# More output tiles of the first three MLP layers take the 512-column wide matmul path

A Trainium2 kernel in raw Bass, reviewed for correctness before it was run.

## The reference

~~~python
import numpy as np
import jax
import jax.numpy as jnp
def _softmax(x, axis=-1):
    return jax.nn.softmax(x, axis=axis)
def _gelu(x):
    return jax.nn.gelu(x, approximate=True)
def _silu(x):
    return jax.nn.silu(x)
def _sigmoid(x):
    return jax.nn.sigmoid(x)
def _layernorm(x, axis=-1, eps=1e-05):
    m = jnp.mean(x, axis=axis, keepdims=True)
    v = jnp.var(x, axis=axis, keepdims=True)
    return (x - m) / jnp.sqrt(v + eps)
def _scatter_add(tgt, idx, src, axis=0):
    return tgt.at[idx].add(src)
def _segment_sum(src, seg, n):
    return jax.ops.segment_sum(src, seg, n)
kernel_name = 'mk_rec_standalone_d1_rec_r8_69cc1f'
def setup_inputs(seed: int=0):
    np.random.seed(seed)
    _w = jnp.asarray
    def _rec_inputs():
        import jax
        import jax.numpy as jnp
        _rk = jax.random.key(seed)
        r_bottom_output = -0.000185639 + 0.999941 * jax.random.normal(jax.random.fold_in(_rk, 1), (2048, 27, 128), jnp.float32)
        r_bottom_mlp_output = -1.39393e-06 + 0.999914 * jax.random.normal(jax.random.fold_in(_rk, 2), (2048, 128), jnp.float32)
        return (r_bottom_output, r_bottom_mlp_output)
    r_bottom_output, r_bottom_mlp_output = _rec_inputs()
    def _L0_rec_setup():
        import jax, jax.numpy as jnp
        import numpy as np
        B, F, D = (4096, 27, 128)
        NUM_PAIRS = F * (F - 1) // 2
        NUM_INTER = D + NUM_PAIRS + 1
        MLP_SIZES = [1024, 1024, 512, 256]
        OUT_DIM = 1
        _TRIL_I, _TRIL_J = np.tril_indices(F, -1)
        def _interact(bottom_output, bottom_mlp_output):
            dots = jnp.einsum('bfd,bgd->bfg', bottom_output, bottom_output)
            pairs = dots[:, _TRIL_I, _TRIL_J]
            pad = jnp.zeros((bottom_mlp_output.shape[0], 1), bottom_mlp_output.dtype)
            return jnp.concatenate([bottom_mlp_output, pairs, pad], axis=1)
        key = jax.random.key(seed)
        ks = jax.random.split(key, 16)
        inp = {'bottom_output': jax.random.normal(ks[0], (B, F, D), jnp.float32), 'bottom_mlp_output': jax.random.normal(ks[1], (B, D), jnp.float32)}
        dims = [NUM_INTER] + MLP_SIZES
        k = 2
        for li in range(len(MLP_SIZES)):
            fan_in, fan_out = (dims[li], dims[li + 1])
            w = jax.random.normal(ks[k], (fan_out, fan_in), jnp.float32) / np.sqrt(fan_in)
            if li == 0:
                w = w.at[:, -1].set(0.0)
            inp[f'w{li}'] = w
            inp[f'b{li}'] = jnp.zeros((fan_out,), jnp.float32)
            k += 1
        inp['w_out'] = jax.random.normal(ks[k], (OUT_DIM, MLP_SIZES[-1]), jnp.float32) / np.sqrt(MLP_SIZES[-1])
        inp['b_out'] = jnp.zeros((OUT_DIM,), jnp.float32)
        return inp
    _L0_rec_all = _L0_rec_setup()
    _L0_rec_in = {k: v for k, v in _L0_rec_all.items() if k in ('w0', 'b0', 'w1', 'b1', 'w2', 'b2', 'w3', 'b3', 'w_out', 'b_out')}
    del _L0_rec_all
    return {'r_bottom_output': r_bottom_output, 'r_bottom_mlp_output': r_bottom_mlp_output, 'L0_rec_w0': _L0_rec_in['w0'], 'L0_rec_b0': _L0_rec_in['b0'], 'L0_rec_w1': _L0_rec_in['w1'], 'L0_rec_b1': _L0_rec_in['b1'], 'L0_rec_w2': _L0_rec_in['w2'], 'L0_rec_b2': _L0_rec_in['b2'], 'L0_rec_w3': _L0_rec_in['w3'], 'L0_rec_b3': _L0_rec_in['b3'], 'L0_rec_w_out': _L0_rec_in['w_out'], 'L0_rec_b_out': _L0_rec_in['b_out']}
def reference(r_bottom_output, r_bottom_mlp_output, L0_rec_w0, L0_rec_b0, L0_rec_w1, L0_rec_b1, L0_rec_w2, L0_rec_b2, L0_rec_w3, L0_rec_b3, L0_rec_w_out, L0_rec_b_out):
    import jax
    import jax.numpy as jnp
    def _L0_rec_ref(bottom_output, bottom_mlp_output, w0, b0, w1, b1, w2, b2, w3, b3, w_out, b_out):
        import jax, jax.numpy as jnp
        import numpy as np
        B, F, D = (4096, 27, 128)
        NUM_PAIRS = F * (F - 1) // 2
        NUM_INTER = D + NUM_PAIRS + 1
        MLP_SIZES = [1024, 1024, 512, 256]
        OUT_DIM = 1
        _TRIL_I, _TRIL_J = np.tril_indices(F, -1)
        def _interact(bottom_output, bottom_mlp_output):
            dots = jnp.einsum('bfd,bgd->bfg', bottom_output, bottom_output)
            pairs = dots[:, _TRIL_I, _TRIL_J]
            pad = jnp.zeros((bottom_mlp_output.shape[0], 1), bottom_mlp_output.dtype)
            return jnp.concatenate([bottom_mlp_output, pairs, pad], axis=1)
        x = _interact(bottom_output, bottom_mlp_output)
        for w, b in ((w0, b0), (w1, b1), (w2, b2), (w3, b3)):
            x = jax.nn.relu(x @ w.T + b)
        return x @ w_out.T + b_out
    y = _L0_rec_ref(r_bottom_output, r_bottom_mlp_output, L0_rec_w0, L0_rec_b0, L0_rec_w1, L0_rec_b1, L0_rec_w2, L0_rec_b2, L0_rec_w3, L0_rec_b3, L0_rec_w_out, L0_rec_b_out)
    return y
_drawn_inputs = setup_inputs
def setup_inputs(seed=0):
    import zlib
    import numpy as np
    out = dict(_drawn_inputs(seed))
    spreads = {'L0_rec_b0': (0.0, 0.8),
     'L0_rec_b1': (0.0, 0.8),
     'L0_rec_b2': (0.0, 0.761),
     'L0_rec_b3': (0.0, 0.678)}
    factors = {}
    for name, (base, spread) in spreads.items():
        noise = np.random.default_rng([zlib.crc32(name.encode()), seed]).standard_normal(out[name].shape)
        drawn = base * np.exp(spread * noise) if base else spread * noise
        out[name] = jnp.asarray(drawn.astype(out[name].dtype))
    for name, factor in factors.items():
        out[name] = (out[name] * factor).astype(out[name].dtype)
    return out
~~~

## The kernel before

This version passed the check below.

~~~python
from contextlib import ExitStack
import concourse.bass as bass
from concourse import mybir
F32 = mybir.dt.float32
F32R = mybir.dt.float32r
ALU = mybir.AluOpType
ACT = mybir.ActivationFunctionType
BATCH, FEATS, DIM = 2048, 27, 128
PAIRS = FEATS * (FEATS - 1) // 2
LAYERS = [(DIM + PAIRS + 1, 1024), (1024, 1024), (1024, 512), (512, 256)]
P = 128
CHUNK = 256
CHUNKS = BATCH // CHUNK
GROUP = 4
RUN = CHUNK // GROUP
GROUP_ROWS = GROUP * FEATS
QUAD = 32
UNIT_GROUPS = 4
UNIT_COLS = UNIT_GROUPS * GROUP_ROWS
UNITS = RUN // UNIT_GROUPS
ROWS_RING = 4
K_TILES = [-(-k // P) for k, _ in LAYERS]
M_TILES = [m // P for _, m in LAYERS]
TILE0 = [sum(K_TILES[j] * M_TILES[j] for j in range(n)) for n in range(5)]
W0_GROUPS = TILE0[1] // 4
W_GROUPS = TILE0[4] // 4 + 1
W0_ALL, SMALL, W1_ALL = list(range(W0_GROUPS)), [W0_GROUPS], list(range(9, 25))
W2_ALL, W3_ALL = list(range(25, 33)), list(range(33, 35))
ORDER = W0_ALL + SMALL + W1_ALL + W2_ALL + W3_ALL
BEFORE_CHUNK, LATE_WEIGHTS = ORDER.index(W1_ALL[0]), ORDER.index(W2_ALL[0])
HIGH, LOW, ALL = (0, 1), (2,), (0, 1, 2)
FIRST_SLOT = [sum(M_TILES[:n]) for n in range(4)]
SLOTS = sum(M_TILES)
LAST_LAYER = [(0, 0, 3, HIGH), (1, 0, 3, HIGH), (0, 3, 4, HIGH), (1, 3, 4, HIGH), (0, 0, 4, LOW), (1, 0, 4, LOW)]
ACC_RING, GRAM_RING, TURN_RING = 3, 4, 2
XT_RING, XT_LAG = 8, 2
assert ACC_RING + 1 + GRAM_RING == 8
RING_OF = [n % 3 for n in range(SLOTS - 1)] + [1]
HOOK, FIRST_HOOK, UNITS_A_HOOK, HOOKS_A_BURST = 36, 6, 2, 2
W1_EARLY, FIRST_UNIT, LATE_HOOK = 7, 6, 22
AHEAD, AHEAD_HOOK = 2, 48
AHEAD_UNITS = AHEAD * UNITS_A_HOOK
FULL_ROWS = 112
EARLY_SLOTS, SHORT_LAG = 8, 2
WIDE = [(0, m) for m in range(1, 6)] + [(1, m) for m in range(1, 6)] + [(2, 1)]
FULL_RING = 4
OUT_HOOK, EARLY_TILES = 1, 4
def groups_for(layer, m):
    first = ORDER.index([W0_ALL, W1_ALL, W2_ALL, W3_ALL][layer][0])
    return first + (m + 1) * K_TILES[layer] // 4
def slot_before(slot, first):
    def bank(of):
        return ACC_RING if first and of == ACC_RING else RING_OF[of % SLOTS]
    for of in range(slot - 1, -1 if first else slot - 1 - SLOTS, -1):
        if bank(of) == bank(slot):
            return of
    return None
def slot_of(layer, m):
    return FIRST_SLOT[layer] + m
PIECES = [(0, 9, 14, 0), (9, 4, 14, P), (13, 5, 13, P + 56), (18, 8, 13, 2 * P)]
PIECES_OF = [sum(q // P == t for _, _, _, q in PIECES) for t in range(3)]
BAND = [(q + i * nk, nk) for f, nf, nk, q in PIECES for i in range(nf)]
PAD_ROW, TILE_ROWS = 2 * P + 8 * 13, [9 * 14, 4 * 14 + 5 * 13, 8 * 13 + 1]
assert sum(nk for _, nk in BAND) == PAIRS and len(BAND) == FEATS - 1
def band_of_rows():
    out = []
    for a in range(1, FEATS):
        place = []
        for b in range(a):
            flat = min(x for x in (b * FEATS + a, a * FEATS + b) if 1 <= x % (FEATS + 1) <= BAND[x // (FEATS + 1)][1])
            place.append(BAND[flat // (FEATS + 1)][0] + flat % (FEATS + 1) - 1)
        b = 0
        while b < a:
            n = 1
            while b + n < a and place[b + n] - place[b + n - 1] == (place[b + 1] - place[b]) > 0:
                n += 1
            out.append((a * (a - 1) // 2 + b, n, place[b], place[b + 1] - place[b] if n > 1 else 1))
            b += n
    return out
ROW_RUNS = band_of_rows()
assert len({q + i * d for _, n, q, d in ROW_RUNS for i in range(n)}) == PAIRS
def unit_steps(n, ahead):
    steps = []
    for i in range(UNITS_A_HOOK):
        if n < UNITS // UNITS_A_HOOK:
            steps.append(("raw", ahead, n * UNITS_A_HOOK + i))
    if n and n % HOOKS_A_BURST == 0:
        for u in range((n - HOOKS_A_BURST) * UNITS_A_HOOK, n * UNITS_A_HOOK):
            steps.append(("gram", ahead, u))
    return steps
UNIT_HOOKS = UNITS // UNITS_A_HOOK + 1
def first_steps():
    steps = []
    for u in range(UNITS + XT_LAG):
        if u < UNITS:
            steps.append(("turn", u))
        if 1 <= u <= SHORT_LAG:
            steps.append(("early", u - 1))
        elif u >= XT_LAG + SHORT_LAG:
            steps.append(("early", u - XT_LAG))
    steps += [("spill",), ("mlp",)] + [("weights", n) for n in range(BEFORE_CHUNK)]
    return steps + [("gather",)]
def first_hooks():
    places = [FIRST_UNIT + 5 * i for i in range(UNIT_HOOKS)]
    hooks = [[] for _ in range(3 * sum(K_TILES[n] * M_TILES[n] for n in range(3)) // FIRST_HOOK)]
    for n in range(BEFORE_CHUNK + W1_EARLY, LATE_WEIGHTS):
        hooks[n - BEFORE_CHUNK - W1_EARLY].append(("weights", n))
    for u, place in enumerate(places):
        hooks[place] += unit_steps(u, 1)
    for n in range(LATE_WEIGHTS, W_GROUPS):
        hooks[LATE_HOOK + 3 * (n - LATE_WEIGHTS)].append(("weights", n))
    assert places[-1] < AHEAD_HOOK
    for n in range(AHEAD):
        hooks[AHEAD_HOOK + 6 * n] += unit_steps(n, 2)
    return hooks
def hooks_of(now, ahead):
    hooks = [unit_steps(n, 1) for n in range(AHEAD, UNIT_HOOKS)] if now else []
    if ahead:
        hooks += [[] for _ in range(len(hooks), 3 * TILE0[2] // HOOK)] + [unit_steps(n, 2) for n in range(AHEAD)]
    return hooks
def chunk_steps(now, ahead, first):
    steps, done = [], 0
    hooks = first_hooks() if first else hooks_of(now, ahead)
    every = FIRST_HOOK if first else HOOK
    hooks.reverse()
    def products(layer, m, k, k1, parts):
        nonlocal done
        while k < k1:
            n = k1 - k
            n = max(1, min(n, (every - done % every) // len(parts)))
            steps.append(("mm", layer, m, k, k + n, parts))
            k += n
            done += len(parts) * n
            passed = done % every < len(parts) * n
            if passed and hooks:
                steps.extend(hooks.pop())
            if passed and done // every == OUT_HOOK:
                steps.append(("out",))
    if first:
        steps += [("mm", 0, m, 0, 1, ALL) for m in range(EARLY_TILES)]
        steps += [("weights", BEFORE_CHUNK + n) for n in range(W1_EARLY)] + [("pairs", 0)]
    for layer in range(3):
        for m in range(M_TILES[layer]):
            if (layer, m) == (2, 2) and now:
                steps.append(("mlp",))
            k = 1 if first and layer == 0 and m < EARLY_TILES else 0
            for parts in (HIGH, LOW) if m == 0 else (ALL,):
                products(layer, m, k, K_TILES[layer], parts)
    assert not any(hooks)
    if now:
        steps.append(("pairs", 1))
    steps += [("mm", 3) + piece for piece in LAST_LAYER]
    return steps
def steps_of(c):
    fixed = isinstance(c, int)
    return chunk_steps(not (fixed and c == CHUNKS - 1), not (fixed and c >= CHUNKS - 2), fixed and c == 0)
def dlrm_program(nc, x, x_mlp, w0, b0, w1, b1, w2, b2, w3, b3, w_out, b_out, y):
    weights = [w0, w1, w2, w3]
    biases = [b0, b1, b2, b3]
    with ExitStack() as ctx:
        def sb(name, shape, dt=F32):
            return ctx.enter_context(nc.sbuf_tensor(name, shape, dt))
        def sem(name):
            return ctx.enter_context(nc.semaphore(name))
        def shared(*specs):
            with ExitStack() as inner:
                return [inner.enter_context(nc.sbuf_tensor(n, s, F32)) for n, s in specs]
        w_hi = sb("w_hi", [P, TILE0[4] * P], F32R)
        w_raw, = shared(("w_raw", [P, TILE0[4] * P]))
        w_lo = sb("w_lo", [P, TILE0[4] * P], F32R)
        x0 = sb("x0", [P, 4, 2, CHUNK], F32R)
        pairs = sb("pairs", [P, 3, CHUNK])
        h_full = sb("h_full", [P, FULL_RING, CHUNK])
        stage_pairs, = shared(("stage_pairs", [P, 8, PAIRS + 1]))
        _, weighted = shared(("weighted_gap", [P, 5 * 2 * CHUNK]), ("weighted", [P, CHUNK]))
        h_a = sb("h_a", [P, 8, 2, CHUNK], F32R)
        early_rows, = shared(("early_rows", [P, EARLY_SLOTS, UNIT_GROUPS, DIM]))
        h_b = sb("h_b", [P, 8, 2, CHUNK], F32R)
        rows = sb("rows", [P, ROWS_RING, UNIT_GROUPS, DIM])
        mlp_rows = sb("mlp_rows", [P, 2, P])
        xt = sb("xt", [P, XT_RING, UNIT_GROUPS, GROUP * QUAD])
        grams = sb("grams", [P, FEATS, RUN])
        ident = sb("ident", [P, P])
        stage_small, = shared(("stage_small", [24, P]))
        y_row = sb("y_row", [1, CHUNK])
        small_t = sb("small_t", [P, 24])
        ones = sb("ones", [P, 1], F32R)
        bout = sb("bout", [1, 1])
        acc = ctx.enter_context(nc.psum_tensor("acc", [P, ACC_RING, 512], F32))
        side_ps = ctx.enter_context(nc.psum_tensor("side_ps", [P, 512], F32))
        gram_ps = ctx.enter_context(nc.psum_tensor("gram_ps", [P, GRAM_RING, 512], F32))
        small_loaded = sem("small_loaded")
        w0_pairs_loaded = sem("w0_pairs_loaded")
        w0_in_order = sem("w0_in_order")
        w0_dense_loaded = sem("w0_dense_loaded")
        w1_loaded = [sem(f"w1_loaded{i}") for i in range(4)]
        w2_loaded = [sem(f"w2_loaded{i}") for i in range(2)]
        w3_loaded = sem("w3_loaded")
        early_loaded = [sem(f"early_loaded{i}") for i in range(UNITS)]
        rows_loaded = [sem(f"rows_loaded{i}") for i in range(ROWS_RING)]
        mlp_loaded = sem("mlp_loaded")
        ident_ready = sem("ident_ready")
        pairs_zeroed = sem("pairs_zeroed")
        xt_zeroed = sem("xt_zeroed")
        w_turned = sem("w_turned")
        w_hi_done = sem("w_hi_done")
        w_done = sem("w_done")
        turned = sem("turned")
        xt_done = sem("xt_done")
        gram_done = sem("gram_done")
        grams_done = sem("grams_done")
        spilled = sem("spilled")
        gathered = [sem(f"gathered{t}") for t in range(3)]
        pairs_hi_done = sem("pairs_hi_done")
        pairs_done = sem("pairs_done")
        filled = sem("filled")
        drained = sem("drained")
        low_moved = sem("low_moved")
        halves_added = sem("halves_added")
        high_done = sem("high_done")
        split_done = sem("split_done")
        mlp_turned = sem("mlp_turned")
        mlp_hi_done = sem("mlp_hi_done")
        mlp_done = sem("mlp_done")
        weighed = sem("weighed")
        summed_hi_done = sem("summed_hi_done")
        summed_done = sem("summed_done")
        out_filled = sem("out_filled")
        out_drained = sem("out_drained")
        y_stored = sem("y_stored")
        step_n, step_u, step_c = FEATS * DIM, UNIT_GROUPS * GROUP * FEATS * DIM, CHUNK * FEATS * DIM
        full_dims = [[DIM, FULL_ROWS], [GROUP * step_n, UNIT_GROUPS], [1, DIM]]
        x_full = bass.AP(x.tensor, 0, [[step_c, CHUNKS - 1], [step_u, UNITS]] + full_dims)
        block_dims = [[FEATS * DIM, UNIT_GROUPS * GROUP], [1, QUAD]]
        x_blocks = [bass.AP(x.tensor, QUAD * q, [[step_c, CHUNKS], [step_u, UNITS], [DIM, QUAD]] + block_dims)
                    for q in range(DIM // QUAD)]
        mlp_view = x_mlp.rearrange("(c t p) d -> c p t d", t=2, p=P)
        y_view = y.rearrange("(c n) o -> c o n", n=CHUNK)
        blocks = nc.dram_tensor("blocks", (QUAD, FEATS, CHUNK), F32).ap()
        def split_count(c, slot):
            return c * FIRST_SLOT[3] + slot + 1
        def wide_count(c, layer, m):
            return (c - 1) * len(WIDE) + WIDE.index((layer, m)) + 1
        def slot_count(c, slot):
            return c * SLOTS + slot + 1
        def acc_slot(c, slot):
            if isinstance(c, int) and c == 0 and slot == ACC_RING:
                return side_ps[:, :]
            return acc[:, RING_OF[slot], :]
        def is_wide(c, layer, m):
            return (layer, m) in WIDE and not (isinstance(c, int) and c == 0)
        def turned_bank(u):
            return side_ps if u % TURN_RING else acc[:, ACC_RING - 1]
        mlp_bank = side_ps[:, 0:CHUNK]
        out_bank = side_ps[0:1, CHUNK:]
        def in_tile(layer, k):
            src = x0 if layer == 0 else h_b if layer == 2 else h_a
            return src[:, k]
        def weight(part, layer, m, k):
            t = TILE0[layer] + m * K_TILES[layer] + k
            return part[:, t * P:(t + 1) * P]
        def weight_bank(n):
            return gram_ps[:, n % GRAM_RING, :] if n < LATE_WEIGHTS else side_ps[:, :]
        def raw_rows(n):
            k = 512 if n == 0 else LAYERS[n][0]
            return w_raw[:, TILE0[n] * P:TILE0[n + 1] * P].rearrange("p (m k) -> p m k", k=k)
        def samples(u):
            return xt[:, u % XT_RING].rearrange("p j (s f) -> p j s f", s=GROUP)[:, :, :, 0:FEATS]
        def gram_found(u):
            return gram_ps[:, u % GRAM_RING, 0:P].rearrange("p (j f) -> p j f", f=QUAD)[:, :, 0:FEATS]
        def gram_place(u):
            return grams[:, :, u * UNIT_GROUPS:(u + 1) * UNIT_GROUPS].rearrange("p g j -> p j g")
        def turned_cols(u):
            return turned_bank(u)[:, 0:UNIT_COLS].rearrange("p (j s f) -> p j s f", s=GROUP, f=FEATS)
        def spill_quad(engine, s):
            engine.dma_start(blocks[:, :, s * RUN:(s + 1) * RUN], grams[QUAD * s:QUAD * (s + 1)]).then_inc(spilled, 16)
        def gather_piece(engine, f, nf, nk, q):
            src = bass.AP(blocks.tensor, ((FEATS + 1) * f + 1) * CHUNK, [[(FEATS + 1) * CHUNK, nf], [CHUNK, nk], [1, CHUNK]])
            engine.dma_start(pairs[q % P:q % P + nf * nk, q // P], src).then_inc(gathered[q // P], 16)
        def early_rows_of(u):
            if u < EARLY_SLOTS:
                return early_rows[:, u]
            u -= EARLY_SLOTS
            return rows[:, u] if u < ROWS_RING else early_rows[:, u - ROWS_RING]
        def tile_of_group(g):
            return 4 * (g if g < W0_GROUPS else g - 1)
        def cols(ap):
            return ap.rearrange("p (s i) -> p s i", s=GROUP)
        def by_sample(ap):
            return ap.rearrange("p (i s) -> p s i", s=GROUP)
        block = ctx.enter_context(nc.Block())
        @block.sync
        def _(sp):
            def load_early(u):
                if u >= EARLY_SLOTS + ROWS_RING:
                    sp.wait_ge(turned, u - EARLY_SLOTS - ROWS_RING + 1)
                sp.dma_start(early_rows_of(u)[0:FULL_ROWS], x_full[0, u]).then_inc(early_loaded[u], 16)
            def load_rows(d, u):
                if isinstance(d, int) and d == 1 and u < ROWS_RING:
                    sp.wait_ge(turned, EARLY_SLOTS + u + 1)
                else:
                    sp.wait_ge(xt_done, d * UNITS + u + 1 - ROWS_RING)
                r = u % ROWS_RING
                for q in range(DIM // QUAD):
                    dst = rows[QUAD * q:QUAD * (q + 1), r].rearrange("p j (a i) -> p (j a) i", i=QUAD)
                    if isinstance(d, int) and d == CHUNKS - 1:
                        n = FEATS if u == UNITS - 1 else QUAD
                        src = bass.AP(x.tensor, d * step_c + u * step_u + QUAD * q, [[DIM, n]] + block_dims)
                        sp.dma_start(dst[0:n], src).then_inc(rows_loaded[r], 16)
                    else:
                        sp.dma_start(dst, x_blocks[q][d, u]).then_inc(rows_loaded[r], 16)
            def load_weights(layer, w, m0, m1, loaded):
                sp.dma_start(raw_rows(layer)[:, m0:m1, :],
                             w.rearrange("(m p) k -> p m k", p=P)[:, m0:m1, :]).then_inc(loaded, 16)
            def spill(d, quads=range(GROUP)):
                sp.wait_ge(grams_done, d * UNITS + UNITS)
                for s in quads:
                    spill_quad(sp, s)
            def gather(d, pieces=PIECES):
                sp.wait_ge(spilled, (d + 1) * GROUP * 16)
                if isinstance(d, int) and d == 0:
                    sp.wait_ge(pairs_zeroed, 1)
                for piece in pieces:
                    gather_piece(sp, *piece)
            def load_mlp(d):
                sp.dma_start(mlp_rows[:, :, :], mlp_view[d]).then_inc(mlp_loaded, 16)
            def store_y(c):
                sp.wait_ge(out_drained, c + 1)
                sp.dma_start(y_view[c], y_row[:, :]).then_inc(y_stored, 16)
            def chunk(c):
                sp.wait_ge(mlp_turned, c + 1)
                load_mlp(c + 1)
                start = isinstance(c, int) and c == 0
                for u in range(ROWS_RING if start else ROWS_RING + AHEAD_UNITS, UNITS):
                    load_rows(c + 1, u)
                    if u == UNITS - 4 and not start:
                        store_y(c - 1)
                more = not (isinstance(c, int) and c == CHUNKS - 2)
                if more:
                    for u in range(ROWS_RING):
                        load_rows(c + 2, u)
                spill(c + 1)
                gather(c + 1)
                if more:
                    for u in range(ROWS_RING, ROWS_RING + AHEAD_UNITS):
                        load_rows(c + 2, u)
            w0_rows = w0.rearrange("(m p) k -> p m k", p=P)
            for u in range(9):
                load_early(u)
            sp.dma_start(stage_pairs[:, :, :], w0_rows[:, :, DIM:]).then_inc(w0_pairs_loaded, 16)
            for u in range(9, UNITS):
                load_early(u)
            sp.dma_start(raw_rows(0)[:, :, 0:DIM], w0_rows[:, :, 0:DIM]).then_inc(w0_dense_loaded, 16)
            load_mlp(0)
            r = 0
            for b, m in zip(biases + [w_out], M_TILES + [2]):
                src = b.rearrange("o (m p) -> (o m) p", p=P) if b is w_out else b.rearrange("(m p) -> m p", p=P)
                sp.dma_start(stage_small[r:r + m, :], src).then_inc(small_loaded, 16)
                r += m
            sp.dma_start(bout[:, :], b_out.rearrange("(o n) -> o n", o=1)).then_inc(small_loaded, 16)
            for i in range(3):
                load_weights(1, w1, 2 * i, 2 * i + 2, w1_loaded[i])
            spill(0, (0, 1))
            gather(0, PIECES[0::2])
            load_weights(1, w1, 6, 8, w1_loaded[3])
            for u in range(ROWS_RING):
                load_rows(1, u)
            for i in range(2):
                load_weights(2, w2, 2 * i, 2 * i + 2, w2_loaded[i])
            load_weights(3, w3, 0, 2, w3_loaded)
            chunk(0)
            with sp.Fori(1, CHUNKS - 2) as c:
                chunk(c)
            chunk(CHUNKS - 2)
            store_y(CHUNKS - 2)
            store_y(CHUNKS - 1)
            sp.wait_ge(y_stored, 16 * CHUNKS)
        @block.gpsimd
        def _(pool):
            nc.gpsimd.memset(ident[:], 0.0).then_inc(ident_ready, 1)
            pool.wait_ge(ident_ready, 1)
            nc.gpsimd.affine_select(out=ident[:], in_=ident[:], compare_op=ALU.not_equal, fill=1.0, base=0,
                                    pattern=[[-1, P]], channel_multiplier=1).then_inc(ident_ready, 1)
            nc.gpsimd.memset(pairs[:], 0.0).then_inc(pairs_zeroed, 1)
            for t, n in enumerate(TILE_ROWS):
                nc.gpsimd.memset(raw_rows(0)[:, :, DIM + t * P + n:DIM + (t + 1) * P], 0.0)
            pool.wait_ge(w0_pairs_loaded, 16)
            ordered = raw_rows(0)[:, :, DIM:]
            for col, n, q, step in ROW_RUNS:
                nc.gpsimd.tensor_copy(ordered[:, :, q:q + (n - 1) * step + 1:step], stage_pairs[:, :, col:col + n])
            nc.gpsimd.tensor_copy(ordered[:, :, PAD_ROW:PAD_ROW + 1], stage_pairs[:, :, PAIRS:]).then_inc(w0_in_order, 1)
            def split_low(c, layer, m):
                slot, h = slot_of(layer, m), h_b if layer == 1 else h_a
                pool.wait_ge(high_done, split_count(c, slot))
                nc.gpsimd.tensor_tensor(h[:, m, 1, :], h_full[:, slot % FULL_RING, :], h[:, m, 0, :].bitcast(F32),
                                        ALU.subtract).then_inc(split_done, 1)
            def chunk(c):
                for step in steps_of(c):
                    if step[0] == "mm":
                        _, layer, m, _, k1, parts = step
                        if k1 == K_TILES[layer] and 2 in parts and layer < 3:
                            split_low(c, layer, m)
            chunk(0)
            with pool.Fori(1, CHUNKS - 2) as c:
                chunk(c)
            chunk(CHUNKS - 2)
            chunk(CHUNKS - 1)
        @block.tensor
        def _(pe):
            def turn_weights(n):
                g, bank, ring = ORDER[n], weight_bank(n), GRAM_RING
                if n < ring:
                    pe.wait_ge(grams_done, UNITS + 1 - ring + n)
                elif ring <= n < LATE_WEIGHTS:
                    pe.wait_ge(w_done, n + 1 - ring)
                else:
                    pe.wait_ge(w_done, n)
                    pe.wait_ge(drained, slot_count(0, ACC_RING))
                if g == W0_GROUPS:
                    pe.wait_ge(small_loaded, 6 * 16)
                    last = nc.tensor.transpose(bank[:, 0:24], stage_small[0:24, :], ident[0:24, 0:24])
                    last.then_inc(w_turned, 1)
                    return
                if g < W0_GROUPS:
                    layer, m, part = 0, g, 0
                    if g == 0:
                        pe.wait_ge(w0_in_order, 1)
                        pe.wait_ge(w0_dense_loaded, 16)
                else:
                    row, part = (g - W0_GROUPS - 1) // 2, (g - W0_GROUPS - 1) % 2
                    if row < 8:
                        layer, m, loaded = 1, row, w1_loaded[row // 2]
                    elif row < 12:
                        layer, m, loaded = 2, row - 8, w2_loaded[(row - 8) // 2]
                    else:
                        layer, m, part, loaded = 3, g - W3_ALL[0], 0, w3_loaded
                    if part == 0:
                        pe.wait_ge(loaded, 16)
                src = raw_rows(layer)[:, m, :]
                for k in range(4):
                    at = (4 * part + k) * P
                    last = nc.tensor.transpose(bank[:, k * P:(k + 1) * P], src[:, at:at + P], ident[:])
                last.then_inc(w_turned, 1)
            def turn_rows(u, src):
                for j in range(UNIT_GROUPS):
                    last = nc.tensor.transpose(turned_bank(u)[:, j * GROUP_ROWS:(j + 1) * GROUP_ROWS],
                                               src[0:GROUP_ROWS, j, :], ident[0:GROUP_ROWS, 0:GROUP_ROWS])
                last.then_inc(turned, 1)
            def turn_early(u):
                pe.wait_ge(early_loaded[u], 16)
                if u >= TURN_RING:
                    pe.wait_ge(xt_done, u + 1 - TURN_RING)
                turn_rows(u, early_rows_of(u))
            def gram(d, u):
                pe.wait_ge(xt_done, d * UNITS + u + 1)
                if isinstance(d, int) and d == 0 and u == 0:
                    pe.wait_ge(xt_zeroed, 1)
                if isinstance(d, int) and d == 1 and u < GRAM_RING:
                    if u == 0:
                        pe.wait_ge(w_done, LATE_WEIGHTS)
                elif not (isinstance(d, int) and d == 0 and u < GRAM_RING):
                    pe.wait_ge(grams_done, d * UNITS + u + 1 - GRAM_RING)
                for j in range(UNIT_GROUPS):
                    for s in range(GROUP):
                        at = slice(QUAD * s, QUAD * (s + 1))
                        last = nc.tensor.matmul(gram_found(u)[at, j], xt[:, u % XT_RING, j, at], samples(u)[:, j, s],
                                                start=True, stop=True, tile_position=(0, QUAD * s))
                last.then_inc(gram_done, 1)
            def turn_mlp(d):
                pe.wait_ge(mlp_loaded, (d + 1) * 16)
                if isinstance(d, int) and d == 0:
                    pe.wait_ge(xt_done, UNITS)
                else:
                    pe.wait_ge(mlp_done, d)
                if isinstance(d, int) and d == 1:
                    pe.wait_ge(w_done, W_GROUPS)
                for t in range(2):
                    last = nc.tensor.transpose(mlp_bank[:, t * P:(t + 1) * P], mlp_rows[:, t, :], ident[:])
                last.then_inc(mlp_turned, 1)
            def products(c, layer, m, k0, k1, parts):
                slot = slot_of(layer, m)
                if k0 == 0 and 0 in parts:
                    if isinstance(c, int) and c == 0:
                        pe.wait_ge(w_done, W0_GROUPS if layer == 0 and m >= 4 else groups_for(layer, m))
                    of = slot_before(slot, isinstance(c, int) and c == 0)
                    if of is not None:
                        pe.wait_ge(drained, slot_count(c, of))
                for k in range(k0, k1):
                    if layer == 0 and m == 0:
                        if k == 0:
                            pe.wait_ge(mlp_done, c + 1)
                        else:
                            pe.wait_ge(pairs_done if 2 in parts else pairs_hi_done, c * 3 + k)
                    if layer > 0 and m == 0:
                        pe.wait_ge(split_done if 2 in parts else high_done, split_count(c, slot_of(layer - 1, k)))
                    found, src, ends = acc_slot(c, slot), in_tile(layer, k), k == K_TILES[layer] - 1
                    if is_wide(c, layer, m):
                        nc.tensor.matmul(found, weight(w_hi, layer, m, k), src.rearrange("p h n -> p (h n)"),
                                         start=(k == 0), stop=False)
                        last = nc.tensor.matmul(found[:, 0:CHUNK], weight(w_lo, layer, m, k), src[:, 0, :],
                                                start=False, stop=ends)
                    else:
                        for n in parts:
                            wp, xp = ((w_hi, 0), (w_lo, 0), (w_hi, 1))[n]
                            last = nc.tensor.matmul(found[:, 0:CHUNK], weight(wp, layer, m, k), src[:, xp, :],
                                                    start=(k == 0 and n == 0), stop=(ends and n == 2))
                if k1 == K_TILES[layer] and 2 in parts:
                    last.then_inc(filled, 1)
            def out_row(c):
                if not (isinstance(c, int) and c == 0):
                    pe.wait_ge(out_drained, c)
                if isinstance(c, int) and c == CHUNKS - 1:
                    for m in range(2):
                        pe.wait_ge(drained, slot_count(c, slot_of(3, m)))
                        last = nc.tensor.matmul(out_bank, small_t[:, SLOTS + m:SLOTS + m + 1], h_full[:, m, :],
                                                start=(m == 0), stop=(m == 1))
                    last.then_inc(out_filled, 1)
                    return
                pe.wait_ge(summed_done, c + 1)
                for part in range(2):
                    last = nc.tensor.matmul(out_bank, ones[:], h_a[:, 4, part, :], start=(part == 0), stop=(part == 1))
                last.then_inc(out_filled, 1)
            def chunk(c):
                for step in steps_of(c):
                    if step[0] == "mm":
                        products(c, *step[1:])
                    elif step[0] == "gram":
                        gram(c + step[1], step[2])
                    elif step[0] == "weights":
                        turn_weights(step[1])
                    elif step[0] == "out" and not (isinstance(c, int) and c == 0):
                        out_row(c - 1)
                    elif step[0] == "mlp":
                        turn_mlp(c + 1)
            pe.wait_ge(ident_ready, 2)
            for step in first_steps():
                if step[0] == "turn":
                    turn_early(step[1])
                elif step[0] == "early":
                    gram(0, step[1])
                elif step[0] == "weights":
                    turn_weights(step[1])
                elif step[0] == "mlp":
                    turn_mlp(0)
            for c in range(CHUNKS):
                chunk(c)
            out_row(CHUNKS - 1)
        @block.scalar
        def _(act):
            def weights_hi(n):
                g, bank = ORDER[n], weight_bank(n)
                act.wait_ge(w_turned, n + 1)
                t = tile_of_group(g)
                if g == W0_GROUPS:
                    last = nc.scalar.activation(small_t[:], bank[:, 0:24], ACT.Copy)
                else:
                    last = nc.scalar.activation(w_hi[:, t * P:(t + 4) * P], bank, ACT.Copy)
                last.then_inc(w_hi_done, 1)
            def early_copy(u):
                act.wait_ge(turned, u + 1)
                if u >= XT_RING:
                    act.wait_ge(gram_done, u + 1 - XT_RING)
                nc.scalar.activation(samples(u), turned_cols(u), ACT.Copy).then_inc(xt_done, 1)
            def move_gram(d, u):
                act.wait_ge(gram_done, d * UNITS + u + 1)
                if u == 0:
                    act.wait_ge(spilled, d * GROUP * 16)
                nc.scalar.activation(gram_place(u), gram_found(u), ACT.Copy).then_inc(grams_done, 1)
            def drain(c, layer, m):
                slot = slot_of(layer, m)
                wait_full(c, slot)
                if isinstance(c, int) and c == 0 and slot == 0:
                    act.wait_ge(w_hi_done, BEFORE_CHUNK)
                nc.scalar.activation(h_full[:, slot % FULL_RING, :], acc_slot(c, slot)[:, 0:CHUNK], ACT.Relu,
                                     bias=small_t[:, slot:slot + 1]).then_inc(drained, 1)
            def wait_full(c, slot):
                act.wait_ge(filled, slot_count(c, slot))
                first = isinstance(c, int) and c == 0
                if slot < 2 and not first:
                    act.wait_ge(weighed, 2 * c - 1 + slot)
                elif slot >= 2 and not (first and slot < FULL_RING):
                    act.wait_ge(split_done, split_count(c, slot) - FULL_RING)
            def move_low(c, layer, m):
                slot = slot_of(layer, m)
                wait_full(c, slot)
                nc.scalar.activation(h_full[:, slot % FULL_RING, :], acc_slot(c, slot)[:, CHUNK:], ACT.Identity,
                                     bias=small_t[:, slot:slot + 1]).then_inc(low_moved, 1)
            def clip_sum(c, layer, m):
                full = h_full[:, slot_of(layer, m) % FULL_RING, :]
                act.wait_ge(halves_added, wide_count(c, layer, m))
                nc.scalar.activation(full, full, ACT.Relu).then_inc(drained, 1)
            def mlp_hi(d):
                act.wait_ge(mlp_turned, d + 1)
                nc.scalar.activation(cols(x0[:, 0, 0, :]), by_sample(mlp_bank), ACT.Copy).then_inc(mlp_hi_done, 1)
            def pairs_hi(d):
                for t in range(3):
                    act.wait_ge(gathered[t], (d + 1) * 16 * PIECES_OF[t])
                    nc.scalar.activation(x0[:, 1 + t, 0, :], pairs[:, t, :], ACT.Copy).then_inc(pairs_hi_done, 1)
            def out_row(c):
                act.wait_ge(out_filled, c + 1)
                if not (isinstance(c, int) and c == 0):
                    act.wait_ge(y_stored, c * 16)
                nc.scalar.activation(by_sample(y_row[:, :]), cols(out_bank), ACT.Identity,
                                     bias=bout[:, :]).then_inc(out_drained, 1)
            def chunk(c):
                for step in steps_of(c):
                    if step[0] == "mm":
                        _, layer, m, _, k1, parts = step
                        if k1 == K_TILES[layer] and 2 in parts:
                            if is_wide(c, layer, m):
                                move_low(c, layer, m)
                            if is_wide(c, layer, m - 1):
                                clip_sum(c, layer, m - 1)
                            if not is_wide(c, layer, m):
                                drain(c, layer, m)
                    elif step[0] == "gram":
                        move_gram(c + step[1], step[2])
                    elif step[0] == "weights":
                        weights_hi(step[1])
                    elif step[0] == "mlp":
                        mlp_hi(c + 1)
                    elif step[0] == "pairs":
                        pairs_hi(c + step[1])
                    elif step[0] == "out" and not (isinstance(c, int) and c == 0):
                        out_row(c - 1)
            for step in first_steps():
                if step[0] == "turn":
                    early_copy(step[1])
                elif step[0] == "spill":
                    act.wait_ge(grams_done, UNITS)
                    for s in (2, 3):
                        spill_quad(nc.scalar, s)
                elif step[0] == "gather":
                    act.wait_ge(spilled, GROUP * 16)
                    act.wait_ge(pairs_zeroed, 1)
                    for piece in PIECES[1::2]:
                        gather_piece(nc.scalar, *piece)
                elif step[0] == "weights":
                    weights_hi(step[1])
                elif step[0] == "mlp":
                    mlp_hi(0)
            chunk(0)
            with act.Fori(1, CHUNKS - 2) as c:
                chunk(c)
            chunk(CHUNKS - 2)
            chunk(CHUNKS - 1)
            out_row(CHUNKS - 1)
        @block.vector
        def _(dve):
            def weights_lo(n):
                g, bank = ORDER[n], weight_bank(n)
                dve.wait_ge(w_hi_done, n + 1)
                t = tile_of_group(g)
                if g == W0_GROUPS:
                    last = nc.vector.tensor_scalar(ones[:], ident[:, 0:1], 0.0, 1.0, ALU.mult, ALU.add)
                else:
                    a, b = t * P, (t + 4) * P
                    last = nc.vector.tensor_tensor(w_lo[:, a:b], bank, w_hi[:, a:b].bitcast(F32), ALU.subtract)
                last.then_inc(w_done, 1)
            def turn_raw(d, u):
                r = u % ROWS_RING
                dve.wait_ge(rows_loaded[r], ((d - 1) * (UNITS // ROWS_RING) + u // ROWS_RING + 1) * 64)
                dve.wait_ge(gram_done, d * UNITS + u + 1 - XT_RING)
                nc.vector.transpose(xt[:, u % XT_RING].rearrange("p j n -> p (j n)"),
                                    rows[:, r].rearrange("p j n -> p (j n)")).then_inc(xt_done, 1)
            def early_move(u):
                dve.wait_ge(gram_done, u + 1)
                nc.vector.tensor_copy(gram_place(u), gram_found(u)).then_inc(grams_done, 1)
            def add_halves(c, layer, m):
                slot = slot_of(layer, m)
                full = h_full[:, slot % FULL_RING, :]
                dve.wait_ge(low_moved, wide_count(c, layer, m))
                nc.vector.tensor_tensor(full, acc_slot(c, slot)[:, 0:CHUNK], full, ALU.add).then_inc(halves_added, 1)
            def split_high(c, layer, m):
                slot, h = slot_of(layer, m), h_b if layer == 1 else h_a
                dve.wait_ge(drained, slot_count(c, slot))
                nc.vector.tensor_copy(h[:, m, 0, :], h_full[:, slot % FULL_RING, :]).then_inc(high_done, 1)
            def weigh(c, m):
                slot = slot_of(3, m)
                full, w = h_full[:, slot % FULL_RING, :], small_t[:, SLOTS + m:SLOTS + m + 1]
                dve.wait_ge(drained, slot_count(c, slot))
                if m == 0:
                    nc.vector.tensor_scalar(weighted[:], full, w, None, ALU.mult).then_inc(weighed, 1)
                    return
                dve.wait_ge(weighed, 2 * c + 1)
                nc.vector.scalar_tensor_tensor(weighted[:], full, w, weighted[:], ALU.mult,
                                               ALU.add).then_inc(weighed, 1)
                dve.wait_ge(weighed, 2 * c + 2)
                nc.vector.tensor_copy(h_a[:, 4, 0, :], weighted[:]).then_inc(summed_hi_done, 1)
                dve.wait_ge(summed_hi_done, c + 1)
                nc.vector.tensor_tensor(h_a[:, 4, 1, :], weighted[:], h_a[:, 4, 0, :].bitcast(F32),
                                        ALU.subtract).then_inc(summed_done, 1)
            def mlp_lo(d):
                dve.wait_ge(mlp_hi_done, d + 1)
                nc.vector.tensor_tensor(cols(x0[:, 0, 1, :]), by_sample(mlp_bank), cols(x0[:, 0, 0, :].bitcast(F32)),
                                        ALU.subtract).then_inc(mlp_done, 1)
            def pairs_lo(d):
                for t in range(3):
                    dve.wait_ge(pairs_hi_done, d * 3 + t + 1)
                    nc.vector.tensor_tensor(x0[:, 1 + t, 1, :], pairs[:, t, :], x0[:, 1 + t, 0, :].bitcast(F32),
                                            ALU.subtract).then_inc(pairs_done, 1)
            def chunk(c):
                for step in steps_of(c):
                    if step[0] == "mm":
                        _, layer, m, _, k1, parts = step
                        if k1 == K_TILES[layer] and 2 in parts:
                            if is_wide(c, layer, m):
                                add_halves(c, layer, m)
                            if is_wide(c, layer, m - 1):
                                split_high(c, layer, m - 1)
                            if layer < 3 and not is_wide(c, layer, m):
                                split_high(c, layer, m)
                            elif layer == 3 and not (isinstance(c, int) and c == CHUNKS - 1):
                                weigh(c, m)
                    elif step[0] == "raw":
                        turn_raw(c + step[1], step[2])
                    elif step[0] == "weights":
                        weights_lo(step[1])
                    elif step[0] == "mlp":
                        mlp_lo(c + 1)
                    elif step[0] == "pairs":
                        pairs_lo(c + step[1])
            nc.vector.memset(xt.rearrange("p r j (s f) -> p (r j s) f", f=QUAD)[:, :, FEATS:], 0.0).then_inc(xt_zeroed, 1)
            for step in first_steps():
                if step[0] == "early":
                    early_move(step[1])
                elif step[0] == "weights":
                    weights_lo(step[1])
                elif step[0] == "mlp":
                    mlp_lo(0)
            chunk(0)
            with dve.Fori(1, CHUNKS - 2) as c:
                chunk(c)
            chunk(CHUNKS - 2)
            chunk(CHUNKS - 1)
_INS = ['r_bottom_output', 'r_bottom_mlp_output', 'L0_rec_w0', 'L0_rec_b0', 'L0_rec_w1', 'L0_rec_b1', 'L0_rec_w2',
        'L0_rec_b2', 'L0_rec_w3', 'L0_rec_b3', 'L0_rec_w_out', 'L0_rec_b_out']
_OUTS = [((2048, 1), 'float32')]
def kernel(**inputs):
    import numpy as _np
    import concourse.bacc as _bacc
    from concourse import mybir as _mybir
    from concourse.bass_utils import run_bass_kernel_spmd as _run
    nc = _bacc.Bacc("TRN2", target_bir_lowering=False, num_devices=1, dynamic_dma_scratch_size=2048)
    arrays, args = {}, []
    for name in _INS:
        a = _np.ascontiguousarray(inputs[name])
        arrays[f"in_{name}_dram"] = a
        args.append(nc.dram_tensor(f"in_{name}_dram", a.shape, _mybir.dt.from_np(a.dtype), kind="ExternalInput").ap())
    for i, (shape, dtype) in enumerate(_OUTS):
        dt = _mybir.dt.from_np(_np.dtype(dtype))
        args.append(nc.dram_tensor(f"out_{i}_dram", shape, dt, kind="ExternalOutput").ap())
    dlrm_program(nc, *args)
    r = _run(nc, [arrays], core_ids=[0])
    return r.results[0]["out_0_dram"]
~~~

## The change

The MLP emulates fp32 products with three float32r matmuls per tile: high×high, low×high and high×low. For tiles listed in `WIDE`, one 512-column matmul streams both halves of the input against `w_hi`, and a 256-column matmul adds the `w_lo` term, so two instructions replace three. The change adds tile 6 of layers 0 and 1 and tile 2 of layer 2 to that list. From chunk 1 on, fourteen tiles a chunk use the wide path instead of eleven, which shifts work from the tensor engine to the scalar and vector engines.

~~~diff
--- before.py
+++ after.py
@@ -41,9 +41,9 @@
 AHEAD, AHEAD_HOOK = 2, 48
 AHEAD_UNITS = AHEAD * UNITS_A_HOOK
 FULL_ROWS = 112
 EARLY_SLOTS, SHORT_LAG = 8, 2
-WIDE = [(0, m) for m in range(1, 6)] + [(1, m) for m in range(1, 6)] + [(2, 1)]
+WIDE = [(0, m) for m in range(1, 7)] + [(1, m) for m in range(1, 7)] + [(2, 1), (2, 2)]
 FULL_RING = 4
 OUT_HOOK, EARLY_TILES = 1, 4
 def groups_for(layer, m):
     first = ORDER.index([W0_ALL, W1_ALL, W2_ALL, W3_ALL][layer][0])
~~~

## The check

The check is the build for the chip, then a run in the instruction-level simulator with its race detector on. The run must end, and the outputs must be finite and agree with the reference within bounds. The ways it can end:

A. it passes
B. a data race: two accesses to the same memory (SBUF, PSUM or DRAM) that nothing orders, a PSUM bank conflict among them
C. a semaphore race: a wait that different increments can meet, or an increment or clear that is not ordered with a wait and can change what the wait sees
D. deadlock or hang: instructions wait on each other for ever, whether the build finds the cycle, the simulator stops, or the run times out
E. NaN or inf turns up in an output or on the way
F. wrong values: finite, but they differ from the reference by more than the check allows
G. a read of memory that was never written or still holds another tile's data, or an access out of bounds
H. the build refuses the kernel: no space, an operand or instruction that the hardware rules do not allow, or a check of the builder such as low-precision accumulation
I. the chip stops the program with an error

## The review, before the run

The edit touches only the list `WIDE`. It reaches the code through `is_wide`, `wide_count` and the step bodies on PE, ACT and DVE. The newly wide slots are 6, 14 and 18, in `acc` banks 0, 2 and 0. Chunk 0 stays narrow everywhere.

**Deferred clip.** A wide tile m is finished by `clip_sum(c, layer, m - 1)` at the step of tile m+1, so the last tile of a layer must not be wide. Layers 0 and 1 have 8 tiles, and m=7 is narrow: ACT does `clip_sum` of 6, then `drain` of 7. Layer 2 has 4 tiles, and m=3 does `clip_sum` of 2, then `drain` of 3. No tile is left unclipped.

**Order of `drained`, `high_done`, `split_done`.** Waits on these count slots in order. `move_low` does not raise `drained`. ACT at (2,1), (2,2), (2,3) runs `move_low` 17; `move_low` 18, `clip_sum` 17; `clip_sum` 18, `drain` 19. The increments stay in slot order, 22 a chunk. DVE's `split_high` follows in the same order, and Pool gives 20 a chunk.

**`low_moved`, `halves_added`.** `wide_count` is `(c - 1) * len(WIDE) + WIDE.index((layer, m)) + 1`. The length is now 14 and the list is in execution order. ACT and DVE each give 14 increments a chunk from chunk 1, reaching 98 after chunk 7. Each semaphore has a single producer engine.

**PSUM banks.** A wide tile fills a whole bank. ACT reads columns 256 and up after `filled`. DVE reads 0:256 after `low_moved`. PE reuses the bank only after `drained`, which follows `halves_added`.
- Slot 9 waits for slot 6, and slot 17 for slot 14.
- Slot 0 of the next chunk resolves to `of = -4`, which is slot 18 of the previous chunk.
- Slot 20 (bank 2) waits for 17; slot 21 (bank 1) waits for 19.
- `side_ps` and `gram_ps` do not share these banks.

**Accumulation flags.** The `w_hi` matmul with `start=(k == 0)` opens the whole bank at k=0, and later matmuls add. The next narrow tile starts the bank again. Slot 5 before slot 8 already had this shape.

**`h_full` ring of 4.** `wait_full` asks for `split_count(c, slot) - FULL_RING`, so slot s waits for the split of s-4. Slot 18 waits for 14. Slot 2 of the next chunk waits for count c*20-1, which includes slot 18. Slots 0 and 1 wait on `weighed`. In-place add and clip are ordered by `halves_added` and `drained`.

**Deadlock, the least trusted place.** In layer 2, `split_high` of slot 18 now follows the hook at product 360, so DVE performs two ahead `turn_raw` steps first.
- Those steps need `gram_done` for units 10 and 11 of chunk c+1, issued at product 252.
- They also need rows for units 2 and 3 of c+2. SP loads these after `xt_done` of units 14 and 15, from the hook at 216, and before it spills.
- SP's earlier `store_y` needs only the out row from product 36.

None of these waits on slot 18. Layer 3's wait on `high_done` for k=2 is met at step (2,3), which PE finishes before layer 3. The `pairs` step comes after that clip.

The `mlp` step before (2,2) sits between `move_low` 17 and `clip_sum` 17, as before, and depends on neither. The hook at 252 splits (1,6) in mid-accumulation; (1,3) was already split that way at 180.

**Operands.** New tiles all have m>0, so they run with `ALL`. The m=0 LOW pass has already waited for every low half (`mlp_done`, `pairs_done`, `split_done`), so streaming both halves reads finished data. `h_a[:, 4]` and `weighted` are overwritten by (0,4) and (0,5), after the out row on PE; tile 6 does not alias them.

**Build and numerics.** No buffer or semaphore is added. The 512-column float32r shape is already in use. The same three products and bias are summed, with ReLU after the full sum.

Chances: A 93%, B 2%, C 0.5%, D 2%, E 0.3%, F 1%, G 0.4%, H 0.6%, I 0.2%.

Forecast: A

## The result

The version passed the check. It also gave the right result on a Trainium2 chip.

## An earlier try

An earlier version of this change deadlocked:

~~~text
DeadlockException: Deadlock detected!
simulate(): machine quiescent with 42 timeline(s) still parked — deadlock:
  core 0 I-2616: parked on DeviceAcquire { device: Engine { engine: PE, component: WAIT_STAGE }, role: OTHER, parts: DeviceParts { mask: 65535, mode: 0 } }
  core 0 I-2616: parked on SemWait { wait: SyncWait { sync_type: semaphore, id: 152, ant_name: Some("high_done"), wait_mode: sem_ge_imm, wait_value: Some(28), wait_reg: None }, receive_overhead_ns: 29 }
  core 0 I-2617: parked on DeviceAcquire { device: Engine { engine: PE, component: WAIT_STAGE }, role: OTHER, parts: DeviceParts { mask: 65535, mode: 0 } }
  core 0 I-2619: parked on DeviceAcquire { device: Engine { engine: PE, component: WAIT_STAGE }, role: OTHER, parts: DeviceParts { mask: 65535, mode: 0 } }
  core 0 I-2621: parked on DeviceAcquire { device: Engine { engine: PE, component: WAIT_STAGE }, role: OTHER, parts: DeviceParts { mask: 65535, mode: 0 } }
  core 0 I-2623: parked on DeviceAcquire { device: Engine { engine: PE, component: WAIT_STAGE }, role: OTHER, parts: DeviceParts { mask: 65535, mode: 0 } }
[cut]
~~~

From that version to this one:

~~~diff
--- before.py
+++ after.py
@@ -42,7 +42,7 @@
 AHEAD_UNITS = AHEAD * UNITS_A_HOOK
 FULL_ROWS = 112
 EARLY_SLOTS, SHORT_LAG = 8, 2
-WIDE = [(0, m) for m in range(1, 8)] + [(1, m) for m in range(1, 8)] + [(2, 1), (2, 2)]
+WIDE = [(0, m) for m in range(1, 7)] + [(1, m) for m in range(1, 7)] + [(2, 1), (2, 2)]
 FULL_RING = 4
 OUT_HOOK, EARLY_TILES = 1, 4
 def groups_for(layer, m):
~~~

## Why

**The last tile of a layer must stay narrow.** A wide tile is finished one step late. At the step for tile m, ACT runs `clip_sum(c, layer, m - 1)` and DVE runs `split_high(c, layer, m - 1)` under `if is_wide(c, layer, m - 1):`. With `range(1, 7)`, tile 7 of layers 0 and 1 is narrow and its step finishes tile 6. In layer 2, the step for tile 3 finishes tile 2.

The earlier try decides this point. It had `range(1, 8)`, and its PE parked on `high_done` with `wait_value: Some(28)`. `split_count` is `c * FIRST_SLOT[3] + slot + 1`, so 28 = 1·20 + 7 + 1: chunk 1, slot 7, which is tile (0,7).

In code order:
- At step (0,7), DVE runs `add_halves` for tile 7 and `split_high` for tile 6. `high_done` is then 20 + 7 = 27. The test `not is_wide(c, layer, m)` skips tile 7.
- At step (1,0), PE waits for 28 at k=7 of the HIGH pass.
- DVE's next increment of `high_done` is the split of (1,0). The deferred test there asks about (1,-1), so tile 7 is never finished. That split waits for `drained` 31.
- `drained` stands at 22 + 7 = 29. ACT's next increment is the drain of (1,0), which waits for `filled` 31.
- PE gives that `filled` only after the LOW pass of (1,0), behind its own wait.

The holder is therefore a step that no engine issues. Lowering the two range ends from 8 to 7 is the whole difference from that try, and this version passed. Tile (1,7) had the same fault there, but the run stopped before it.

**Counts.** `wide_count` multiplies by `len(WIDE)`, now 14, and takes the index in the list. ACT raises `low_moved` and DVE raises `halves_added` in execution order, 14 times a chunk from chunk 1. A list in another order would give wait values that an earlier tile could meet (not run).

**PSUM banks.** ACT reads `acc_slot(c, slot)[:, CHUNK:]` after `filled`. DVE reads columns 0:256 after `dve.wait_ge(low_moved, wide_count(c, layer, m))`. PE opens a wide tile's bank again only after `pe.wait_ge(drained, slot_count(c, of))`, and `clip_sum` raises `drained` after `halves_added`. Slot 18's bank is next taken by slot 0 of the following chunk, which waits for slot 18.

**The `h_full` ring.** `split_count(c, slot) - FULL_RING` makes slot s wait for the split of slot s-4. ACT runs `move_low` of s before `clip_sum` of s-1, so the ring needs slack. With one buffer, `move_low` would wait for a split that its own later clip must release (not run).

**The moved split in layer 2.** The split of slot 18 now falls behind the hook at product 360. DVE's two `turn_raw` steps there need units 10 and 11 of chunk c+1, whose grams PE issues at product 180, and rows that SP loads after the turns at product 216. Neither depends on slot 18.

**Numerics.** The same three products are summed, and ReLU comes after the full sum.

No run shown separates the last five points. The pass covers them together. Nothing shown gives the time gained.

## On a chip

This version also gave the right result on a Trainium2 chip, so the simulator pass is confirmed by that run as far as its output shows. The Trainium skill's "PSUM — Partial Sum Buffer" says that two engines on one bank and quadrant at once raise an error and mostly give wrong data; the code keeps ACT and DVE apart on a wide bank through `low_moved`. Other timings on the chip rest on nothing shown.

## The review in hindsight

The forecast was right. The deciding step was "A wide tile m is finished by `clip_sum(c, layer, m - 1)` at the step of tile m+1, so the last tile of a layer must not be wide." That is the rule the earlier try broke, and the review then checked it for layers 0, 1 and 2 by tile number.

There is one real slip, harmless here. The review says the grams of units 10 and 11 are "issued at product 252". `unit_steps(6, 1)` issues grams 8 to 11. `hooks_of` starts at n=2, so n=6 is the fifth hook, at 5·36 = 180. Product 252 carries n=8, with units 12 to 15. Both lie before product 360, so the conclusion stands.

The review put the least trust in the layer 2 hook. The earlier run shows that the end of a layer was the sharper edge, which the review had already closed.

## What to carry to other kernels

When an item's work is finished at the next item's step, check the last item of every group: if no later step picks it up, its increment is never issued and the waiters park. When a table of indices drives such a scheme, test each end of each range against the code that finishes the item. A stuck wait value can be turned back into trip and tile through the counting formula, as 28 = 20 + 7 + 1 does here. Then look for the missing increment as well as for a cycle.
